# A change to a kernel

A Trainium2 kernel in raw Bass. Each change is traced through the code before it is run; then its result is given, and at the end why.

## The inputs

The reference program's inputs, by name, type and shape:

~~~text
L0_attn_x: float32 [4, 256, 256]
L0_attn_Wq: float32 [256, 256]
L0_attn_bq: float32 [256]
L0_attn_Wk: float32 [256, 256]
L0_attn_bk: float32 [256]
L0_attn_Wv: float32 [256, 256]
L0_attn_bv: float32 [256]
L0_attn_Wo: float32 [256, 256]
L0_attn_bo: float32 [256]
L0_ffn_router_weight: float32 [64, 256]
L0_ffn_gate_up_proj: float32 [64, 256, 192]
L0_ffn_down_proj: float32 [64, 96, 256]
L0_c: float32 [4, 256]
L0_wmod: float32 [256, 1536]
~~~

## The kernel

This version passes the check below. Parts that the changes do not touch are left out, as marked.

~~~python
import concourse.bass as bass
from concourse import mybir
from contextlib import ExitStack
def adaln_moe_program(nc, x, wqkvT, bias, woT, routerT, gate_up, down, cond, wmod,
                      rope, consts, token_ids, out):
    FP32, BF16, FP16 = mybir.dt.float32, mybir.dt.bfloat16, mybir.dt.float16
    I32, U32 = mybir.dt.int32, mybir.dt.uint32
    ACT, ALU, AX = mybir.ActivationFunctionType, mybir.AluOpType, mybir.AxisListType
    B, S, H = x.shape
    P = 128
    TPB = S // P
    HC = H // P
    NH = 16
    D = H // NH
    E, _, GU = gate_up.shape
    I = GU // 2
    K = 8
    CAP = 128
    TOK = B * S
    SLOTS = E * CAP
    ROW = H + 4
    NACC = 4
    ACCROWS = TOK + CAP
    EW = HC * (GU + 1) + H
    EARLY = 32
    GRP = 8
    SCALE = 1.0 / float(D) ** 0.5
    EPS = 1e-5
    FAR = -3.0e38
    BIGSLOT = 2 * SLOTS
    slot_rows = nc.dram_tensor("slot_rows", [SLOTS, ROW], FP32, kind="Internal").ap()
    sums = [nc.dram_tensor(f"sum{a}", [ACCROWS, H], FP32, kind="Internal").ap() for a in range(NACC)]
    BY_POOL = 1
    LAST = GRP
    mod_dram = nc.dram_tensor("mod_rows", [B, 6 * H], FP32, kind="Internal").ap()
    ctx = ExitStack()
    with ctx:
        def sb(name, shape, dt=FP32):
            return ctx.enter_context(nc.sbuf_tensor(name, shape, dt))
        def sem(name):
            return ctx.enter_context(nc.semaphore(name))
        arena = sb("arena", [P, E * EW])
# ... lines 43 to 51 left out
        NXE = 8
# ... lines 53 to 79 left out
        SC = TPB * S - P
# ... lines 81 to 97 left out
        h2T = scratch([HC, S])
        mod_sb = scratch([6 * H], parts=B)
        before = region(arena, EARLY * EW, EARLY * EW + 2 * 4 * SC)
        wmod_sb = before([HC, 6 * H])
        at = EARLY * EW + 2 * 4 * SC + TPB * NH * 32
        before = region(arena, at, at + NH * S)
        bias_p = before([3, P], BF16, parts=4 * H // P)
        at += NH * S // 2 + HC * S + TPB * H + (TPB + 1) * 2 * H + TPB * NH * 4 * D
        before = region(arena, at, at + 8 * H)
        bias_f = before([2, P], parts=4 * H // P)
        at += 2 * 512
        before = region(arena, at, at + 4 * H)
        mod_t = before([2, 2, H], parts=B)
        early = region(stage, 0, stage.shape[1])
        rope_sb = sb("rope_sb", [P, TPB, 2, D])
# ... lines 113 to 123 left out
        condT = sb("condT", [P, 4, HC, B])
        modT = sb("modT", [P, 4, B])
        stats = sb("stats", [P, B * TPB, 6])
        mv1 = sb("mv1", [P, B * TPB, 2])
# ... lines 128 to 145 left out
        bank = [ctx.enter_context(nc.psum_tensor(f"bank{i}", [P, 512], FP32)) for i in range(8)]
        bank16 = [b[:, :].bitcast(FP16) for b in bank]
        bankb = [b[:, :].bitcast(BF16) for b in bank]
        s_c = sem("consts_loaded")
        s_m = sem("wmod_loaded")
        s_x0 = sem("first_x_loaded")
        s_x = sem("x_loaded")
        s_w2 = sem("wo_and_router_loaded")
        s_w = sem("attn_weights_loaded")
        s_bias = sem("bias_loaded")
        s_b3 = sem("bias3_moved")
        s_md = sem("mod_stored")
        s_mb = sem("mod_broadcast")
        s_ew = sem("early_experts_loaded")
        s_lw = [sem(f"late_experts_loaded{n}") for n in range(3)]
        s_fill = sem("slots_filled")
        s_zero = sem("zero_row_ready")
        vch = sem("vector_chain")
        ach = sem("scalar_chain")
        gch = sem("gpsimd_chain")
        g_csts = sem("consts_converted")
        g_zv = sem("v_zeroed")
        s_ct = sem("cond_loaded")
        s_m0 = sem("wmod_front_loaded")
        a_tanh = sem("tanh_cond")
        v_silu = sem("silu_ready")
        p_mod = sem("mod_in_banks")
        a_mod = sem("mod_rows_copied")
        v_mod = sem("mod_ready")
        p_modT = sem("modT_in_bank")
        v_modT = sem("modT_ready")
        g_bias = sem("bias_split")
        v_var1 = sem("variance1_ready")
        a_rs1 = sem("rstd1_guess")
        v_xn = sem("xn_ready")
        p_xnT = sem("xnT_in_bank")
        a_h1T = sem("h1T_ready")
        p_qkv = sem("qkv_in_banks")
        v_rope = sem("rope_ready")
        a_hi = sem("high_parts_ready")
        v_split = sem("split_ready")
        a_vaug = sem("v_ready")
        p_qkT = sem("qkT_in_banks")
        v_qT = sem("qT_ready")
        a_kT = sem("kT_ready")
        p_s1 = sem("scores_for_max")
        v_max = sem("max_taken")
        v_neg = sem("neg_max_split")
        p_negT = sem("neg_max_T")
        a_negT = sem("neg_max_T_ready")
        p_s2 = sem("scoresT_in_bank")
        a_exp = sem("probs_ready")
        p_pv = sem("pv_done")
        a_att = sem("att_copied")
        p_attq = sem("att_token_major")
        v_att = sem("att_normalised")
        p_attT = sem("attT_in_bank")
        a_attT = sem("attT_ready")
        p_o = sem("o_proj_done")
# ... lines 205 to 242 left out
        def sum_of(e):
            return e % NACC if e < E - LAST else e % 2
        def adds_before(e, a):
            return sum(1 for n in range(e) if sum_of(n) == a)
        ALL = range(TPB)
        chunks = [(g, 0, 4, 0) for g in range(4)] + [(g, i0, 2, 1) for g in range(4) for i0 in (0, 2)]
        def back_bank(what, alt):
            return bank[{"attT": (6, 3), "o": (7, 1), "h2T": (0, 2), "router": (7, 1)}[what][alt]]
        def tiles(ts):
            return slice(ts[0], ts[-1] + 1)
        def rope_part(t, n):
            return (rope1[:, t, n * H:(n + 1) * H].rearrange("p (h o d) -> p h o d", h=NH, o=1)
                    .broadcast_to([P, NH, 2, D]))
        block = ctx.enter_context(nc.Block())
        def linker(eng, chain):
            n = [0]
            def link(ins):
                n[0] += 1
                ins.then_inc(chain, 1)
                eng.wait_ge(chain, n[0])
            def clear():
                eng.sem_clear(chain)
                n[0] = 0
            return link, clear
        @block.sync
        def _(sp):
# ... lines 269 to 271 left out
            sp.dma_start(bias_f[:, 0, :], bias).then_inc(s_bias, 16)
            sp.dma_start(x_sb[:, 0:TPB, :], xr[:, 0:TPB, :]).then_inc(s_x0, 16)
            sp.dma_start(wmod_sb[:, :, 0:2 * H], wm[:, :, 0:2 * H]).then_inc(s_m0, 16)
            sp.dma_start(cst[:, :], consts).then_inc(s_c, 16)
            sp.dma_start(tok[:, :], token_ids).then_inc(s_c, 16)
            sp.dma_start(rope_sb[:, :, :, :], rope.rearrange("(t p) a d -> p t a d", p=P)).then_inc(s_c, 16)
            sp.wait_ge(g_bias, 1)
            for third in range(3):
                sp.dma_start(bias3[third:third + 1, :].rearrange("c (k n) -> c k n", n=P),
                             bias_p[:, third, :]).then_inc(s_b3, 16)
            sp.dma_start(wqkv_sb, wqkvT.rearrange("(k p) n -> p k n", p=P)).then_inc(s_w, 16)
            sp.dma_start(x_sb[:, TPB:, :], xr[:, TPB:, :]).then_inc(s_x, 16)
            sp.dma_start(wmod_sb[:, :, 2 * H:], wm[:, :, 2 * H:]).then_inc(s_m, 16)
            sp.dma_start(wo_sb, woT.rearrange("(k p) n -> p k n", p=P)).then_inc(s_w2, 16)
            sp.dma_start(router_sb[:, :, :], routerT.rearrange("(k p) n -> p k n", p=P)).then_inc(s_w2, 16)
            def load_experts(e0, n, s):
                some = bass.ds(e0, n)
                for k in range(HC):
                    sp.dma_start(expert_w[:, some, k * (GU + 1):k * (GU + 1) + GU],
                                 gate_up[some, k * P:(k + 1) * P, :].rearrange("e p f -> p e f")).then_inc(s, 16)
                sp.dma_start(expert_w[0:I, some, HC * (GU + 1):EW],
                             down[some, :, :].rearrange("e i h -> i e h")).then_inc(s, 16)
            sp.wait_ge(s_zero, 1)
            def fill_slots(n):
                sp.dma_start(slot_rows[n * 1024:(n + 1) * 1024, :].rearrange("(e c) r -> c e r", c=CAP),
                             zero_row[:, None, :].broadcast_to([P, 8, ROW])).then_inc(s_fill, 16)
            for n in range(2):
                fill_slots(n)
            sp.wait_ge(v_mod, 1)
            sp.dma_start(mod_dram[:, 2 * H:], mod_sb[:, 2 * H:]).then_inc(s_md, 16)
            sp.wait_ge(s_md, 16)
            sp.dma_start(modB, mod_dram[None, :, 2 * H:5 * H].broadcast_to([P, B, 3 * H])).then_inc(s_mb, 16)
            sp.dma_start(gbB[:, :, :], mod_dram[None, :, 5 * H:6 * H].broadcast_to([P, B, H])).then_inc(s_mb, 16)
            for n in range(2, 8):
                fill_slots(n)
            for a in range(NACC):
                sp.dma_start(sums[a].rearrange("(n p) h -> p n h", p=P),
                             zero_row[:, None, 0:H].broadcast_to([P, ACCROWS // P, H])).then_inc(s_fill, 16)
            for e0 in range(0, EARLY, GRP):
                load_experts(e0, GRP, s_ew)
            sp.wait_ge(v_slot, B * TPB)
            load_experts(EARLY, GRP, s_lw[0])
            sp.wait_ge(g_scat, 16 * K * B * TPB)
            def load_slots(i, j, first):
                e = GRP * i + j
                if not first:
                    sp.wait_ge(v_meta, e - GRP + 1)
                    sp.wait_ge(p_xeT, e - GRP + 1)
                sp.dma_start(xe[:, j, :], slot_rows.rearrange("(e c) r -> c e r", c=CAP)[:, e, :]).then_inc(xe_ld[j], 16)
            for j in range(GRP):
                load_slots(0, j, True)
            def load_eight(i, s, first_expert, every):
                for j in range(GRP):
                    load_slots(i, j, False)
                    if s is not None and j % every == 0:
                        load_experts(first_expert + 2 * j // every, 2, s)
            load_eight(1, s_lw[1], EARLY + GRP, 2)
# ... lines 329 to 346 left out
            sp.wait_ge(s_out, 16 * B)
        @block.gpsimd
        def _(pool):
            link, clear = linker(pool, gch)
            nc.gpsimd.memset(ones3, 1.0)
            pool.wait_ge(s_bias, 16)
            link(nc.gpsimd.tensor_copy(bias_p[:, 0, :], bias_f[:, 0, :]))
            link(nc.gpsimd.tensor_tensor(bias_f[:, 1, :], bias_f[:, 0, :], bias_p[:, 0, :], ALU.subtract))
            link(nc.gpsimd.tensor_copy(bias_p[:, 1, :], bias_f[:, 1, :]))
            link(nc.gpsimd.tensor_tensor(bias_f[:, 0, :], bias_f[:, 1, :], bias_p[:, 1, :], ALU.subtract))
            nc.gpsimd.tensor_copy(bias_p[:, 2, :], bias_f[:, 0, :]).then_inc(g_bias, 1)
            link(nc.gpsimd.memset(zero_row[:, :], 0.0))
            pool.wait_ge(s_c, 48)
            nc.gpsimd.tensor_copy(zero_row[:, H + 2:H + 3].bitcast(I32), tok[:, B * TPB:B * TPB + 1]).then_inc(s_zero, 1)
            def fresh_rows(b):
                nc.gpsimd.memset(rows[:, :, H + 3:H + 4], 0.0)
                nc.gpsimd.tensor_copy(rows[:, :, H + 2:H + 3].bitcast(I32),
                                      tok[:, TPB * b:TPB * (b + 1)].rearrange("p (t o) -> p t o", o=1)).then_inc(g_free, 1)
            fresh_rows(0)
            nc.gpsimd.tensor_copy(ident16, ident)
            nc.gpsimd.memset(v_aug, 0.0).then_inc(g_zv, 1)
            pool.wait_ge(g_zv, 1)
            nc.gpsimd.memset(v_aug[:, :, :, D:D + 1], 1.0)
            nc.gpsimd.tensor_copy(identb, ident)
            nc.gpsimd.tensor_copy(maskb, cst[:, P:2 * P]).then_inc(g_csts, 1)
            nc.gpsimd.tensor_copy(maskTb, cst[:, 2 * P:3 * P])
            nc.gpsimd.tensor_copy(prefixb, cst[:, 3 * P:4 * P])
            nc.gpsimd.tensor_copy(pickb[:, :, :], cst[:, 4 * P:4 * P + NH, None].broadcast_to([P, NH, P])).then_inc(g_csts, 1)
            pool.wait_ge(s_w2, 32)
            def router_columns(e0, e1):
                for k in range(HC):
                    c = k * (GU + 1) + GU
                    nc.gpsimd.tensor_copy(expert_w[:, e0:e1, c:c + 1],
                                          router_sb[:, k, e0:e1].rearrange("p (e o) -> p e o", o=1)).then_inc(g_rcol, 1)
            router_columns(0, EARLY)
            pool.wait_ge(s_fill, 16 * (8 + NACC))
            def scatter(b):
                src, idx = rows, slot_idx
                pool.wait_ge(g_free, b + 1)
                if b < B - 1:
                    pool.wait_ge(v_slot, TPB * (b + 1))
                    nc.gpsimd.tensor_copy(sent_idx[:, :, :], slot_idx[:, :, :])
                    nc.gpsimd.tensor_copy(sent[:, :, :], rows[:, :, :]).then_inc(g_sent, 1)
                    pool.wait_ge(g_sent, b + 1)
                    fresh_rows(b + 1)
                    src, idx = sent, sent_idx
                for t in range(TPB):
                    pool.wait_ge(v_slot, TPB * b + t + 1)
                    for k in range(K):
                        pool.indirect_dma_start(
                            slot_rows, bass.IndirectOffsetOnAxis(ap=idx[:, t, k:k + 1], axis=0),
                            src[:, t, :], None, bounds_check=SLOTS - 1, oob_is_err=False).then_inc(g_scat, 16)
            for b in range(B):
                scatter(b)
                pool.wait_ge(g_scat, 16 * K * (b + 1) * TPB)
            router_columns(EARLY, E)
            def add_expert(e):
                a, j = sum_of(e), e % GRP
                pool.wait_ge(v_ye, e + 1)
                if adds_before(e, a):
                    pool.wait_ge(added[a], 16 * adds_before(e, a))
                pool.indirect_dma_start(
                    sums[a], bass.IndirectOffsetOnAxis(ap=meta[:, j, 2:3].bitcast(U32), axis=0),
                    ye[:, j % NACC, :], None, bounds_check=ACCROWS - 1, oob_is_err=True,
                    compute_op=ALU.add).then_inc(added[a], 16)
            for e in range(E):
                add_expert(e)
            ts = slice(TPB * BY_POOL, TPB * BY_POOL + TPB)
            s0, s1 = part[:, 0, BY_POOL, 0, :, :], part[:, 0, BY_POOL, 1, :, :]
            gb = gbB[:, BY_POOL:BY_POOL + 1, :].broadcast_to([P, TPB, H])
            pool.wait_ge(v_pair, 1)
            pool.wait_ge(sum_ld[0][BY_POOL], 32)
            clear()
            link(nc.gpsimd.tensor_tensor(s0, s0, s1, ALU.add))
            link(nc.gpsimd.tensor_tensor(s0, s0, gb, ALU.mult))
            nc.gpsimd.tensor_tensor(x_sb[:, ts, :], x_sb[:, ts, :], s0, ALU.add).then_inc(g_out, 1)
        @block.scalar
        def _(act):
            link, clear = linker(act, ach)
            act.wait_ge(s_ct, 16)
            nc.scalar.activation(condT[:, 1, :, :], condT[:, 0, :, :], ACT.Tanh, scale=0.5).then_inc(a_tanh, 1)
            nc.scalar.preload_act_table_set("natural_log_exp_and_others")
            def rstd_guess(rs):
                link(nc.scalar.activation(rs[:, 1, :], rs[:, 0, :], ACT.Ln))
                return nc.scalar.activation(rs[:, 2, :], rs[:, 1, :], ACT.Exp, scale=-0.5)
            act.wait_ge(v_var1, 1)
            rstd_guess(rs1[:, :, 0:TPB]).then_inc(a_rs1, 1)
            act.wait_ge(v_modT, 1)
            def front(it):
                act.wait_ge(p_xnT, it + 1)
                for k in range(HC):
                    nc.scalar.activation(h1T[:, k, :], bank[3][:, k * S:(k + 1) * S], ACT.Identity,
                                         bias=modT[:, k, bass.ts(it, 1)], scale=modT[:, 2 + k, bass.ts(it, 1)]).then_inc(a_h1T, 1)
            def high(it, t):
                act.wait_ge(v_rope, TPB * it + t + 1)
                nc.scalar.activation(q_split[:, t, :, 0:2, :], rope_part(t, 0), ACT.Copy).then_inc(a_hi, 1)
                nc.scalar.activation(k_split[:, t, :, 0::2, :], rope_part(t, 1), ACT.Copy).then_inc(a_hi, 1)
            def softmax(b, it):
                n = 0
                for g in range(4):
                    if g >= 2:
                        act.wait_ge(p_pv, 4 * b + g - 1)
                    for part in range(3):
                        act.wait_ge(p_s2, 12 * b + n + 1)
                        dst = probT[:, g % 2, part * 512:(part + 1) * 512]
                        nc.scalar.activation(dst, bank[4 + n % 3][:, :], ACT.Exp, scale=SCALE).then_inc(a_exp, 1)
                        n += 1
                    if it is not None and g in (1, 2):
                        high(it, g - 1)
                    if g >= 2:
                        half = g - 2
                        act.wait_ge(p_pv, 4 * b + 2 * half + 2)
                        nc.scalar.activation(att_sb[:, half, :], bank[7][:, :], ACT.Copy).then_inc(a_att, 1)
            def v_copy(it):
                act.wait_ge(p_qkv, TPB * (it + 1))
                nc.scalar.activation(v_aug[:, :, :, 0:D], bank[3][:, :].rearrange("p (t h d) -> p t h d", t=TPB, h=NH),
                                     ACT.Copy).then_inc(a_vaug, 1)
            def k_copy(it, t):
                act.wait_ge(p_qkT, 4 * it + 2 * t + 2)
                src = bank16[(0, 3)[t]].rearrange("p (g q) -> p g q", q=P)
                nc.scalar.activation(kT[:, :, t * P:(t + 1) * P], src, ACT.Copy).then_inc(a_kT, 1)
            def att_copy(ts, n, alt):
                act.wait_ge(p_attT, n)
                q = slice(ts[0] * P, (ts[-1] + 1) * P)
                nc.scalar.activation(attT[:, :, q], back_bank("attT", alt)[:, :].rearrange("p (k q) -> p k q", k=HC)[:, :, q],
                                     ACT.Copy).then_inc(a_attT, 1)
            def rstd(ts, n):
                act.wait_ge(v_x2, n)
                rstd_guess(rs2[:, :, tiles(ts)]).then_inc(a_rs2, 1)
            def h2_copy(ts, n, alt):
                act.wait_ge(p_h2T, n)
                q = slice(ts[0] * P, (ts[-1] + 1) * P)
                nc.scalar.activation(h2T[:, :, q], back_bank("h2T", alt)[:, :].rearrange("p (k q) -> p k q", k=HC)[:, :, q],
                                     ACT.Copy).then_inc(a_h2T, 1)
            def exp_sums(ts, n):
                act.wait_ge(v_top, n)
                for t in ts:
                    nc.scalar.activation(exp8[:, t, :], top8[:, t, :], ACT.Exp, bias=rows[:, t, H:H + 1],
                                         accum_out=sum8[:, t:t + 1]).then_inc(a_sum, 1)
            def negs(it):
                act.wait_ge(p_negT, it + 1)
                nc.scalar.activation(negT, bankb[0][:, 0:S], ACT.Copy).then_inc(a_negT, 1)
            front(0)
            act.wait_ge(v_var1, 2)
            rstd_guess(rs1[:, :, TPB:2 * TPB]).then_inc(a_rs1, 1)
            high(0, 0)
            high(0, 1)
            act.wait_ge(p_mod, 1)
            for n in range(1, 3):
                nc.scalar.activation(mod_sb[:, n * 512:(n + 1) * 512], bank[5 + n][0:B, :], ACT.Copy).then_inc(a_mod, 1)
            act.wait_ge(g_csts, 1)
            v_copy(0)
            k_copy(0, 0)
            k_copy(0, 1)
            front(1)
            act.wait_ge(v_var1, 3)
            rstd_guess(rs1[:, :, 2 * TPB:]).then_inc(a_rs1, 1)
            negs(0)
            def one_round(it, more):
                softmax(it - 1, it)
                v_copy(it)
                k_copy(it, 0)
                att_copy(ALL, it, 0)
                k_copy(it, 1)
                if more:
                    front(it + 1)
                rstd(ALL, it)
                h2_copy(ALL, it, 0)
                exp_sums(ALL, it)
                negs(it)
            with act.Fori(1, B - 1) as it:
                clear()
                one_round(it, True)
            clear()
            one_round(B - 1, False)
            softmax(B - 1, None)
            for t in ALL:
                att_copy((t,), B + t, t)
            rstd((0,), B)
            h2_copy((0,), B, 0)
            rstd((1,), B + 1)
            exp_sums((0,), B)
            h2_copy((1,), B + 1, 1)
            exp_sums((1,), B + 1)
            nc.scalar.preload_act_table_set("exp_and_others")
            def expert_steps(i, j, first, last):
# ... lines 533 to 563 left out
        def _(pe):
            mm = nc.tensor.matmul
            def keep_warm(n, idle=bank[0]):
                for _ in range(n):
                    mm(idle[:, :], onesb, onesb[:, None, :].broadcast_to([P, 4, P]), start=True, stop=True)
# ... lines 569 to 579 left out
            def mod_rows():
                pe.wait_ge(s_m, 16)
                for n in range(1, 3):
                    for k in range(HC):
                        last = mm(bank[5 + n][0:B, :], condT[:, 3, k, :], wmod_sb[:, k, n * 512:(n + 1) * 512],
                                  start=k == 0, stop=k == HC - 1)
                last.then_inc(p_mod, 1)
            def front(it):
                if not isinstance(it, int) or it > 0:
                    pe.wait_ge(a_kT, TPB * it)
                pe.wait_ge(v_xn, it + 1)
                for t in range(TPB):
                    for k in range(HC):
                        last = nc.tensor.transpose(bank[3][:, k * S + t * P:k * S + (t + 1) * P],
                                                   xn[:, t, k * P:(k + 1) * P], ident)
                last.then_inc(p_xnT, 1)
            def qkv(it, t, what=(0, 1)):
                pe.wait_ge(a_h1T, HC * (it + 1))
                for n in what:
                    dst, c0, c1 = ((bank[1 + t][:, :], 0, 2 * H), (bank[3][:, t * H:(t + 1) * H], 2 * H, 3 * H))[n]
                    for k in range(HC):
                        mm(dst, h1T[:, k, t * P:(t + 1) * P], wqkv_sb[:, k, c0:c1], start=k == 0, stop=False)
                    last = mm(dst, ones3, bias3[:, c0:c1], start=False, stop=True)
                if 1 in what:
                    last.then_inc(p_qkv, 1)
            def split_transposes(it, t):
                pe.wait_ge(v_split, TPB * it + t + 1)
                if t == 1:
                    pe.wait_ge(a_vaug, it + 1)
                for src, bk in ((q_split, (1, 2)[t]), (k_split, (0, 3)[t])):
                    flat = src[:, t, :, :, :].rearrange("p h a c -> p (h a c)")
                    for g in range(NH // 2):
                        last = nc.tensor.transpose(bank16[bk][:, g * P:(g + 1) * P], flat[:, g * P:(g + 1) * P], ident16)
                    last.then_inc(p_qkT, 1)
            def scores_for_max(it, n0, n1, b):
                for n in range(n0, n1):
                    g, i0, nh, qt = chunks[n]
                    if n in (0, 4):
                        pe.wait_ge(v_qT, TPB * it + qt + 1)
                        pe.wait_ge(a_kT, TPB * it + qt + 1)
                    r = slice(row0[g], row0[g] + 64)
                    heads = groups[g][i0:i0 + nh]
                    bk = bank[4 + n % 3]
                    if n >= 3:
                        pe.wait_ge(v_max, 12 * it + n - 2)
                    elif b is None and n == 2:
                        pe.wait_ge(v_mod, 1)
                    w = (qt + 1) * P
                    view = bk[:, 0:len(heads) * w].rearrange("p (h k) -> p h k", k=w)
                    mm(view[:, :, w - P:w], identb, maskb[:, None, :].broadcast_to([P, len(heads), P]),
                       start=True, stop=False, skip_group_check=True)
                    for i, h in enumerate(heads):
                        last = mm(view[:, i, :], qT[r, h // 2, qt * P:(qt + 1) * P], kT[r, h // 2, 0:w],
                                  start=False, stop=i == len(heads) - 1, skip_group_check=True)
                    last.then_inc(p_s1, 1)
            def neg_transposes(it):
                pe.wait_ge(v_neg, it + 1)
                for t in range(TPB):
                    last = nc.tensor.transpose(bankb[0][:, t * P:(t + 1) * P],
                                               neg2[:, t, :, :, :].rearrange("p a c h -> p (a c h)"), identb)
                last.then_inc(p_negT, 1)
            def attend(b):
                pe.wait_ge(a_negT, b + 1)
                n = 0
                def pv(g):
                    if g == 0:
                        pe.wait_ge(v_rank, b + 1)
                    pe.wait_ge(a_exp, 12 * b + 3 * g + 3)
                    if g == 2:
                        pe.wait_ge(a_att, 2 * b + 1)
                    for kt in range(TPB):
                        for i, h in enumerate(groups[g]):
                            c = (g % 2) * S
                            src = (probT[:, g % 2, i * S:(i + 1) * S] if kt == 0 else
                                   probT[:, g % 2, 4 * S + i * P:4 * S + (i + 1) * P])
# ... lines 655 to 678 left out
            def att_transposes(b):
                pe.wait_ge(a_att, 2 * b + 2)
                for t in range(TPB):
                    for g in range(4):
                        last = nc.tensor.transpose(bank[4 + t][:, g * P:(g + 1) * P],
                                                   att_sb[:, g // 2, (g % 2) * S + t * P:(g % 2) * S + (t + 1) * P], ident)
                    last.then_inc(p_attq, 1)
            def out_transposes(b, ts, alt):
                for t in ts:
                    pe.wait_ge(v_att, TPB * b + t + 1)
                    for k in range(HC):
                        last = nc.tensor.transpose(back_bank("attT", alt)[:, k * S + t * P:k * S + (t + 1) * P],
                                                   att_tok[:, t, k * P:(k + 1) * P], ident)
                last.then_inc(p_attT, 1)
            def o_proj(ts, n, alt):
                pe.wait_ge(a_attT, n)
                for t in ts:
                    dst = back_bank("o", alt)[:, t * H:(t + 1) * H]
                    for k in range(HC):
                        mm(dst, attT[:, k, t * P:(t + 1) * P], wo_sb[:, k, :], start=k == 0, stop=False)
                    last = mm(dst, ones3, bias3[:, 3 * H:4 * H], start=False, stop=True)
                last.then_inc(p_o, 1)
            def h2_transposes(ts, n, alt):
                pe.wait_ge(v_h2, n)
                for t in ts:
                    for k in range(HC):
                        last = nc.tensor.transpose(back_bank("h2T", alt)[:, k * S + t * P:k * S + (t + 1) * P],
                                                   rows[:, t, k * P:(k + 1) * P], ident)
                last.then_inc(p_h2T, 1)
            def router(ts, n, alt):
                pe.wait_ge(a_h2T, n)
                for t in ts:
                    for k in range(HC):
                        last = mm(back_bank("router", alt)[:, t * E:(t + 1) * E], h2T[:, k, t * P:(t + 1) * P],
                                  router_sb[:, k, :], start=k == 0, stop=k == HC - 1)
                last.then_inc(p_log, 1)
            def ranks(ts, n, alt):
                pe.wait_ge(v_sel, n)
                for t in ts:
                    dst = back_bank("router", alt)[:, 256 + t * E:256 + (t + 1) * E]
                    mm(dst, prefixb, sel[:, t, :], start=True, stop=False)
                    last = mm(dst, onesb, seen[:, t, :], start=False, stop=True)
                last.then_inc(p_cum, 1)
            def one_round(it, more):
                b = it - 1
                attend(b)
                split_transposes(it, 0)
                att_transposes(b)
                split_transposes(it, 1)
                out_transposes(b, ALL, 0)
                scores_for_max(it, 0, 2, b)
                o_proj(ALL, it, 0)
                scores_for_max(it, 2, 5, b)
                if more:
                    front(it + 1)
                    keep_warm(4)
                    qkv(it + 1, 0)
                else:
                    keep_warm(12)
                scores_for_max(it, 5, 7, b)
                keep_warm(2)
                h2_transposes(ALL, it, 0)
                scores_for_max(it, 7, 8, b)
                router(ALL, it, 0)
                scores_for_max(it, 8, 11, b)
                if more:
                    qkv(it + 1, 1, (0,))
                else:
                    keep_warm(6)
                ranks(ALL, it, 0)
                scores_for_max(it, 11, 12, b)
                if more:
                    qkv(it + 1, 1, (1,))
                keep_warm(4 if more else 8)
                neg_transposes(it)
                keep_warm(3, bank[4])
            front(0)
            keep_warm(10)
            pe.wait_ge(s_w, 16)
            pe.wait_ge(s_b3, 48)
            qkv(0, 0)
            qkv(0, 1)
            mod_rows()
            keep_warm(4)
            pe.wait_ge(s_w2, 32)
            pe.wait_ge(g_csts, 1)
            split_transposes(0, 0)
            split_transposes(0, 1)
            scores_for_max(0, 0, 3, None)
            front(1)
            scores_for_max(0, 3, 6, None)
            qkv(1, 0)
            scores_for_max(0, 6, 12, None)
            qkv(1, 1)
            pe.wait_ge(g_csts, 2)
            neg_transposes(0)
            with pe.Fori(1, B - 1) as it:
                one_round(it, True)
            one_round(B - 1, False)
            attend(B - 1)
            att_transposes(B - 1)
            for t in ALL:
                out_transposes(B - 1, (t,), t)
                o_proj((t,), B + t, t)
            for t in ALL:
                keep_warm(4)
                h2_transposes((t,), B + t, t)
                router((t,), B + t, t)
                ranks((t,), B + t, t)
            pe.wait_ge(v_slot, TPB * B)
            pe.wait_ge(g_scat, 16 * K * B * TPB)
            keep_warm(7)
            pe.wait_ge(g_rcol, HC)
            pe.wait_ge(s_ew, 16 * 3 * EARLY // GRP)
            def expert_steps(i, j, first, last_):
                s = GRP * i + j
                if not last_:
                    pe.wait_ge(xe_ld[j], 16 * i + 16)
                    if not (first and j < 2):
                        pe.wait_ge(a_xeT, s - 1)
                    for k in range(HC):
# ... lines 800 to 837 left out
            with pe.Fori(EARLY // GRP + half, E // GRP) as i:
                for j in range(GRP):
                    expert_steps(i, j, False, False)
            for j in range(3):
                expert_steps(E // GRP, j, False, True)
        @block.vector
        def _(dve):
            link, clear = linker(dve, vch)
            V = nc.vector
            V.memset(onesb, 1.0).then_inc(v_ones, 1)
            dve.wait_ge(a_tanh, 1)
            link(V.scalar_tensor_tensor(condT[:, 2, :, :], condT[:, 1, :, :], 1.0, condT[:, 0, :, :], ALU.add, ALU.mult))
            V.tensor_scalar(condT[:, 3, :, :], condT[:, 2, :, :], 0.5, None, ALU.mult).then_inc(v_silu, 1)
            def statistics(n0, n1):
                for n in range(n0, n1):
                    link(V.bn_stats(stats[:, n, :], x_sb[:, n, :]))
                for n in range(n0, n1):
                    link(V.bn_aggr(mv1[:, n, :], stats[:, n, :]))
                V.tensor_scalar(rs1[:, 0, n0:n1], mv1[:, n0:n1, 1], EPS, None, ALU.add).then_inc(v_var1, 1)
            def refine(rs):
                link(V.scalar_tensor_tensor(rs[:, 1, :], rs[:, 2, :], -0.5, rs[:, 2, :], ALU.mult, ALU.mult))
                link(V.tensor_tensor(rs[:, 1, :], rs[:, 1, :], rs[:, 0, :], ALU.mult))
                link(V.scalar_tensor_tensor(rs[:, 3, :], rs[:, 1, :], 1.5, rs[:, 2, :], ALU.add, ALU.mult))
            dve.wait_ge(s_x0, 16)
            statistics(0, TPB)
            dve.wait_ge(p_modT, 1)
            modv = bank[4][:, 0:4 * B].rearrange("p (n b) -> p n b", b=B)
            link(V.tensor_copy(modT[:, 0:2, :], modv[:, 0:2, :]))
            V.tensor_scalar(modT[:, 2:4, :], modv[:, 2:4, :], 1.0, None, ALU.add).then_inc(v_modT, 1)
            dve.wait_ge(a_rs1, 1)
            refine(rs1[:, :, 0:TPB])
            def modulation_rows():
                dve.wait_ge(a_mod, 2)
                link(V.tensor_scalar(mod_sb[:, 4 * H:5 * H], mod_sb[:, 4 * H:5 * H], 1.0, None, ALU.add))
                g = mod_sb[:, 2 * H:].rearrange("p (n h) -> p n h", h=H)[:, 0::3, :]
                link(V.tensor_scalar(mod_t[:, 0, :, :], g, 0.0, 2.0, ALU.is_ge, ALU.mult))
                link(V.tensor_scalar(mod_t[:, 0, :, :], mod_t[:, 0, :, :], 1.0, None, ALU.subtract))
                link(V.scalar_tensor_tensor(mod_t[:, 1, :, :], g, -1.0, g, ALU.mult, ALU.max))
                V.scalar_tensor_tensor(g, mod_t[:, 1, :, :], 0.25, mod_t[:, 0, :, :], ALU.max, ALU.mult).then_inc(v_mod, 1)
            def normalise(it):
                for t in range(TPB):
                    n = TPB * it + t
                    ins = V.tensor_scalar(xn[:, t, :], x_sb[:, n, :], mv1[:, n, 0:1], rs1[:, 3, bass.ts(n, 1)],
                                          ALU.subtract, ALU.mult)
                    if t == TPB - 1:
                        ins.then_inc(v_xn, 1)
                    else:
                        link(ins)
            def rope_tile(it, t):
                dve.wait_ge(p_qkv, TPB * it + t + 1)
                qk = bank[1 + t][:, :]
                pairs = qk.rearrange("p (m i two) -> p m i two", i=D // 2, two=2)
                r2 = rope2.rearrange("p (m i two) -> p m i two", i=D // 2, two=2)
                heads = 2 * NH
                cos = rope_sb[:, t, 0, None, :].broadcast_to([P, heads, D])
                sin = rope_sb[:, t, 1, :].rearrange("p (i two) -> p i two", two=2)
                link(V.tensor_tensor(rope1[:, t, :].rearrange("p (m d) -> p m d", d=D),
                                     qk.rearrange("p (m d) -> p m d", d=D), cos, ALU.mult))
                for o in range(2):
                    link(V.tensor_tensor(r2[:, :, :, o], pairs[:, :, :, 1 - o],
                                         sin[:, None, :, o].broadcast_to([P, heads, D // 2]), ALU.mult))
                V.tensor_tensor(rope1[:, t, :], rope1[:, t, :], rope2, ALU.add).then_inc(v_rope, 1)
                dve.wait_ge(v_rope, TPB * it + t + 1)
            def low(it, t):
                dve.wait_ge(a_hi, 2 * (TPB * it + t + 1))
                link(V.tensor_tensor(q_split[:, t, :, 2:4, :], rope_part(t, 0), q_split[:, t, :, 0:2, :], ALU.subtract))
                V.tensor_tensor(k_split[:, t, :, 1::2, :], rope_part(t, 1), k_split[:, t, :, 0::2, :],
                                ALU.subtract).then_inc(v_split, 1)
            def q_copy(it, t):
                dve.wait_ge(p_qkT, 4 * it + 2 * t + 1)
                src = bank16[(1, 2)[t]].rearrange("p (g q) -> p g q", q=P)
                V.tensor_copy(qT[:, :, t * P:(t + 1) * P], src).then_inc(v_qT, 1)
            def maxima(it, n0, n1):
                for n in range(n0, n1):
                    g, i0, nh, qt = chunks[n]
                    par, half = g // 2, g % 2
                    dve.wait_ge(p_s1, 12 * it + n + 1)
                    w = (qt + 1) * P
                    src = bank[4 + n % 3][:, 0:nh * w].rearrange("p (h k) -> p h k", k=w)
                    h0 = par + 8 * half + 2 * i0
                    V.tensor_reduce(rmax[:, qt, h0:h0 + 2 * nh - 1:2], src, AX.X, ALU.max).then_inc(v_max, 1)
            def split_maxima(it):
                dve.wait_ge(v_max, 12 * (it + 1))
                neg = negr[:, :, None, :].broadcast_to([P, TPB, 2, NH])
                link(V.tensor_scalar(negr[:, :, :], rmax[:, :, :], -1.0, None, ALU.mult))
                link(V.tensor_copy(neg2[:, :, :, 0, :], neg))
                V.tensor_tensor(neg2[:, :, :, 1, :], neg, neg2[:, :, :, 0, :], ALU.subtract).then_inc(v_neg, 1)
            def attention_out(b):
                for t in range(TPB):
                    dve.wait_ge(p_attq, TPB * b + t + 1)
                    src = bank[4 + t][:, :].rearrange("p (m c) -> p m c", c=32)
                    link(V.reciprocal(rden[:, t, :], src[:, :, D]))
                    dst = att_tok[:, t, :].rearrange("p (m par d) -> p par m d", par=2, d=D)
                    V.tensor_tensor(dst, src[:, :, 0:D].rearrange("p (par m) d -> p par m d", par=2),
                                    rden[:, t, :].rearrange("p (par m o) -> p par m o", par=2, o=1).broadcast_to([P, 2, NH // 2, D]),
                                    ALU.mult).then_inc(v_att, 1)
            def residual(b, ts, n, alt):
                dve.wait_ge(p_o, n)
# ... lines 936 to 938 left out
                link(V.tensor_tensor(r2[:, for_all, :], back_bank("o", alt)[:, :].rearrange("p (t h) -> p t h", t=TPB)[:, for_all, :],
                                     mrow(b, 0, ts), ALU.mult))
                link(V.tensor_tensor(xb, xb, r2[:, for_all, :], ALU.add))
                for t in ts:
                    link(V.bn_stats(stats[:, t, :], x_sb[:, TPB * b + t, :]))
                for t in ts:
                    link(V.bn_aggr(mv2[:, t, :], stats[:, t, :]))
                V.tensor_scalar(rs2[:, 0, for_all], mv2[:, for_all, 1], EPS, None, ALU.add).then_inc(v_x2, 1)
            def hidden_rows(b, ts, n):
                a = tiles(ts)
                dve.wait_ge(g_free, b + 1)
                dve.wait_ge(a_rs2, n)
                refine(rs2[:, :, a])
                for t in ts:
                    link(V.tensor_scalar(r2[:, t, :], x_sb[:, TPB * b + t, :], mv2[:, t, 0:1], rs2[:, 3, t:t + 1],
                                         ALU.subtract, ALU.mult))
                link(V.tensor_tensor(r2[:, a, :], r2[:, a, :], mrow(b, 2, ts), ALU.mult))
                V.tensor_tensor(rows[:, a, 0:H], r2[:, a, :], mrow(b, 1, ts), ALU.add).then_inc(v_h2, 1)
            def picks(ts, n, alt):
                a = tiles(ts)
                dve.wait_ge(p_log, n)
                link(V.tensor_copy(logit[:, a, :], back_bank("router", alt)[:, 0:TPB * E].rearrange("p (t e) -> p t e", t=TPB)[:, a, :]))
                for t in ts:
                    link(V.max(top8[:, t, :], logit[:, t, :]))
                V.tensor_scalar(rows[:, a, H:H + 1], top8[:, a, 0:1], -1.0, None, ALU.mult).then_inc(v_top, 1)
                for t in ts:
                    link(V.match_replace(logit_rep[:, t, :], top8[:, t, :], logit[:, t, :], FAR))
                last = V.tensor_tensor(sel[:, a, :], logit[:, a, :], logit_rep[:, a, :], ALU.not_equal)
                for t in ts:
                    if t + 1 < TPB:
                        link(last)
                        last = V.tensor_tensor(seen[:, t + 1, :], seen[:, t, :], sel[:, t, :], ALU.add)
                last.then_inc(v_sel, 1)
                dve.wait_ge(v_sel, n)
            def slots(b, ts, n, alt):
                a = tiles(ts)
                dve.wait_ge(p_cum, n)
                rank = back_bank("router", alt)[:, 256:256 + TPB * E].rearrange("p (t e) -> p t e", t=TPB)[:, a, :]
                link(V.scalar_tensor_tensor(code[:, 0, a, :], rank, float(CAP), sel[:, a, :], ALU.is_le, ALU.mult))
                base = cst[:, None, 4 * P + NH:4 * P + NH + E].broadcast_to([P, len(ts), E])
                V.scalar_tensor_tensor(code[:, 1, a, :], rank, -1.0, base, ALU.mult, ALU.add).then_inc(v_rank, 1)
                dve.wait_ge(v_rank, n + 1)
                link(V.tensor_tensor(code[:, 0, a, :], code[:, 0, a, :], code[:, 1, a, :], ALU.mult))
                if len(ts) == TPB:
                    link(V.tensor_tensor(seen[:, 0, :], seen[:, TPB - 1, :], sel[:, TPB - 1, :], ALU.add))
                for t in ts:
                    link(V.max(code8[:, t, :], code[:, 0, t, :]))
                dve.wait_ge(a_sum, TPB * b + ts[-1] + 1)
                link(V.reciprocal(rows[:, a, H + 1], sum8[:, a]))
                for t in ts:
                    V.tensor_scalar(slot_idx[:, t, :], code8[:, t, :], -1.0, float(BIGSLOT), ALU.mult, ALU.add).then_inc(v_slot, 1)
            def n_chain():
                return chain_count[0]
            chain_count = [0]
            plain_link, plain_clear = link, clear
            def link(ins):
                chain_count[0] += 1
                plain_link(ins)
            def clear():
                chain_count[0] = 0
                plain_clear()
            r2 = rope2.rearrange("p (t h) -> p t h", t=TPB)
            def mrow(b, n, ts):
                return modB[:, bass.ts(b, 1), n * H:(n + 1) * H].broadcast_to([P, len(ts), H])
            normalise(0)
            V.memset(seen[:, :, :], 0.0).then_inc(v_rank, 1)
            dve.wait_ge(v_rank, 1)
            link(V.memset(neg2[:, :, :, :, :], 0.0))
            dve.wait_ge(s_c, 48)
            dve.wait_ge(s_x, 16)
            statistics(TPB, 2 * TPB)
            dve.wait_ge(a_rs1, 2)
            refine(rs1[:, :, TPB:2 * TPB])
            rope_tile(0, 0)
            rope_tile(0, 1)
            low(0, 0)
            low(0, 1)
            normalise(1)
            q_copy(0, 0)
            q_copy(0, 1)
            maxima(0, 0, 2)
            modulation_rows()
            maxima(0, 2, 6)
            statistics(2 * TPB, B * TPB)
            maxima(0, 6, 12)
            dve.wait_ge(a_rs1, 3)
            refine(rs1[:, :, 2 * TPB:])
            split_maxima(0)
            def one_round(it, more):
                b = it - 1
                rope_tile(it, 0)
                rope_tile(it, 1)
                low(it, 0)
                low(it, 1)
                if more:
                    normalise(it + 1)
                q_copy(it, 0)
                attention_out(b)
                q_copy(it, 1)
                maxima(it, 0, 2)
                residual(b, ALL, it, 0)
                maxima(it, 2, 4)
                hidden_rows(b, ALL, it)
                maxima(it, 4, 8)
                picks(ALL, it, 0)
                maxima(it, 8, 12)
                split_maxima(it)
                slots(b, ALL, it, 0)
            with dve.Fori(1, B - 1) as it:
                clear()
                one_round(it, True)
            clear()
            one_round(B - 1, False)
            clear()
            attention_out(B - 1)
            residual(B - 1, (0,), B, 0)
# ... lines 1055 to 1061 left out
            def expert_steps(i, j, first, last_):
# ... lines 1063 to 1068 left out
                if not (first and j < 1) and not (last_ and j > 0):
# ... lines 1070 to 1072 left out
                    if not (first and j < 3):
                        dve.wait_ge(p_hidT, s - 2)
                    link(V.scalar_tensor_tensor(hid0[:, q % 2, :], tanhg[:, q % 2, :], 1.0, gu[:, 0:I], ALU.add, ALU.mult))
                    V.scalar_tensor_tensor(hid[:, q % 2, :], hid0[:, q % 2, :], 0.5, gu[:, I:GU],
                                           ALU.mult, ALU.mult).then_inc(v_hid, 1)
                if not (first and j < 3):
                    q = (j - 3) % GRP
# ... lines 1080 to 1087 left out
                    V.tensor_scalar(ye[:, q % NACC, :], bank[6 + q % 2][:, 0:H], gatew[:, q:q + 1], meta[:, q, 1:2],
                                    ALU.mult, ALU.mult).then_inc(v_ye, 1)
            clear()
            for j in range(GRP):
                expert_steps(0, j, True, False)
            with dve.Fori(1, E // GRP - 1) as i:
                clear()
                for j in range(GRP):
                    expert_steps(i, j, False, False)
            clear()
            def gated(b, pair):
                dve.wait_ge(sum_ld[pair][b], 32)
                ts = slice(TPB * b, TPB * b + TPB)
                s0, s1 = part[:, pair, b, 0, :, :], part[:, pair, b, 1, :, :]
                link(V.tensor_tensor(s0, s0, s1, ALU.add))
                link(V.tensor_tensor(s0, s0, gbB[:, b:b + 1, :].broadcast_to([P, TPB, H]), ALU.mult))
                return V.tensor_tensor(x_sb[:, ts, :], x_sb[:, ts, :], s0, ALU.add)
            for j in range(GRP):
                expert_steps(E // GRP - 1, j, False, False)
# ... lines 1107 to 1115 left out
def kernel(**inputs):
# ... lines 1117 to 1121 left out
    B, S, H = a["attn_x"].shape
    D, P, E, CAP = 16, 128, a["ffn_router_weight"].shape[0], 128
# ... lines 1124 to 1155 left out
    args = [nc.dram_tensor(f"in_{n}", v.shape, mybir.dt.from_np(v.dtype), kind="ExternalInput").ap()
            for n, v in arrays.items()]
    args.append(nc.dram_tensor("out_y", (B, S, H), mybir.dt.float32, kind="ExternalOutput").ap())
# ... lines 1159 to 1162 left out
~~~

## The check

Each version is built for the chip and then run in the instruction-level simulator with its race detector on. The run must end, and the outputs must be finite and agree with the reference within bounds. A version can fail by a data race, a semaphore race, a deadlock, NaN or inf, wrong values, a read of memory that it has not written, or a refusal by the build. The simulator fills memory that was never written with NaN and refuses most reads of bytes that still belong to an earlier tile. The race detector takes semaphore waits and drains, with what follows from them, as order. Queue order serves between TensorE's matmuls and transposes, except in the row-tile case below; on another engine it does not order a compute instruction's write after an earlier compute instruction's read, whatever the distance. It also counts as data races, when nothing orders them, two engines on one PSUM bank and 32-partition quadrant, reads included; two matmuls from different row tiles of one tiling mode into one bank and quadrant; and two Pool instructions in which different Q7 cores both read or both write the same 16 partitions, the cores being counted from each operand's start partition. A wait on an engine's compute instruction covers its earlier compute instructions. Most reads of SBUF or PSUM bytes last written under another tensor's name are refused, padding included.

## Change 1, to the kernel above

~~~diff
--- before.py
+++ after.py
@@ -499,9 +499,9 @@
             k_copy(0, 0)
             k_copy(0, 1)
             front(1)
+            negs(0)
             act.wait_ge(v_var1, 3)
             rstd_guess(rs1[:, :, 2 * TPB:]).then_inc(a_rs1, 1)
-            negs(0)
             def one_round(it, more):
                 softmax(it - 1, it)
                 v_copy(it)
@@ -623,7 +623,7 @@
                     if n >= 3:
                         pe.wait_ge(v_max, 12 * it + n - 2)
                     elif b is None and n == 2:
-                        pe.wait_ge(v_mod, 1)
+                        pe.wait_ge(a_mod, 2)
                     w = (qt + 1) * P
                     view = bk[:, 0:len(heads) * w].rearrange("p (h k) -> p h k", k=w)
                     mm(view[:, :, w - P:w], identb, maskb[:, None, :].broadcast_to([P, len(heads), P]),
@@ -1016,14 +1016,14 @@
             normalise(1)
             q_copy(0, 0)
             q_copy(0, 1)
-            maxima(0, 0, 2)
+            maxima(0, 0, 4)
             modulation_rows()
-            maxima(0, 2, 6)
+            maxima(0, 4, 6)
+            maxima(0, 6, 12)
+            split_maxima(0)
             statistics(2 * TPB, B * TPB)
-            maxima(0, 6, 12)
             dve.wait_ge(a_rs1, 3)
             refine(rs1[:, :, 2 * TPB:])
-            split_maxima(0)
             def one_round(it, more):
                 b = it - 1
                 rope_tile(it, 0)
~~~

### Trace

1. Diff, in order.
- ScalarE prologue: `negs(0)` (bank 0, `negT`, `p_negT`, `a_negT`) moves ahead of the `v_var1` 3 wait and third `rstd_guess`.
- TensorE chunk n=2 of the first scores (bank 6) waits `a_mod` 2, not `v_mod` 1.
- VectorE prologue: maxima 0..3 precede `modulation_rows()`; 4..11 and `split_maxima(0)` precede `statistics(2 * TPB, B * TPB)`, the `a_rs1` 3 wait and `refine`.

2. Does `a_mod` 2 free bank 6? `mod_rows` writes `bank[5 + n]` for n=1,2, that is banks 6 and 7. ScalarE copies both after `p_mod` 1, each with `.then_inc(a_mod, 1)`. Value 2 therefore means both reads completed. VectorE reads only `mod_sb` in `modulation_rows`, never bank 6. `maxima(0, 2)` reads bank 6 after `p_s1` 3, which follows the new wait. No two engines meet on the bank.

3. Can the VectorE order stall TensorE? Chunks 0,1,2 use banks 4,5,6. Chunk 2 needs `a_mod` 2; ScalarE needs `p_mod`, issued earlier on TensorE. TensorE `front(1)` needs `a_kT` 2 and `v_xn` 2; `normalise(1)` stands before all maxima. Chunk 3 needs `v_max` 1 and raises `p_s1` to 4, which `maxima(0, 3)` awaits. `modulation_rows` then needs `a_mod` 2, already reached. Chunk 4 needs `v_qT` 2 and `a_kT` 2, both produced before the maxima or on ScalarE before `front(1)`. It proceeds.

4. Chunks 5..11: chunk n needs `v_max` n-2, for example chunk 7 needs 5 and chunk 11 needs 9. VectorE gives these in order after `modulation_rows`. `qkv(1, 0)` needs `a_h1T` 4, from ScalarE `front(1)`, which still precedes `negs(0)`. `split_maxima(0)` needs `v_max` 12 and gives `v_neg` 1; `neg_transposes(0)` gives `p_negT` 1; `negs(0)` completes. VectorE statistics need no TensorE result and give `v_var1` 3; ScalarE then gives `a_rs1` 3. The chain has no cycle.

5. Did the dropped `v_mod` wait order anything else? The last op of `modulation_rows` reads `mod_t` and `mod_sb` and is not linked. Arena bytes of `mod_t` are reused by later scratch tensors, and queue order does not order a later VectorE write after an earlier read. Maximum 4 comes after that op on VectorE, and chunk 7 on TensorE waits `v_max` 5. VectorE itself waits `v_max` 12 in `split_maxima`. A wait on a compute instruction covers its engine's earlier compute instructions, so round-1 writers on VectorE, and ScalarE through `p_negT`, stand behind the read.

6. One window remains: ScalarE `front(1)` writes `h1T` after chunk 2, formerly behind `v_mod`. Does `mod_t` share bytes with `h1T`? The tenant declarations are left out. The offset sum `HC * S + TPB * H + (TPB + 1) * 2 * H + TPB * NH * 4 * D` skips sizes that fit `h1T`, `xn`, the two rope buffers and the splits. The remaining 8H words fit `att_sb`, `att_tok` and `attT`, all written in round 1. No printed line shows an overlap with `h1T`; the exact tenant stays unseen.

7. SP still waits `v_mod` before storing `mod_sb` and broadcasting `modB`. That point is now later on VectorE, so every order it carried is kept. `residual` is partly left out, but the s_mb path is untouched.

8. Are the statistics ready in time? `statistics(4, B * TPB)` reads `x_sb` after `s_x` 16, already waited. It writes `stats`, `mv1` and `rs1` columns from 4 up; `normalise(1)` reads columns 2 and 3, so nothing collides. `refine` waits `a_rs1` 3, and each of its ops is linked. `normalise(2)` in round 1 reads column 4 afterwards, with values complete.

9. Chain clears: VectorE now ends the prologue with linked ops whose waits are already satisfied when `clear()` runs. ScalarE ends with an `Exp` that raises `a_rs1`, while its linked `Ln` was waited. Neither `sem_clear` meets a pending increment.

10. Bank 0: `negs(0)` reads after `p_negT` 1. TensorE next enters `attend(0)`, which starts with `pe.wait_ge(a_negT, b + 1)`, before `split_transposes(1, 0)` writes bank 0. `negT` has no earlier reader, and `negr`/`neg2` keep their order: the reuse at it=1 follows `p_s1` values that TensorE raises after waiting `v_neg` 1.

11. The riskiest new access is the chunk 2 write to bank 6 without `v_mod`; `pe.wait_ge(a_mod, 2)` closes it. The remaining doubt is the unprinted tenant under `mod_t`. Numbers are unchanged by the moves, and every wait is reachable. The forecast is a pass.

Verdict before the run: it passes the check (chance of passing: 86 in 100).

### Result

The version passed the check.

## Why change 1 passed

A near version failed with a data race:

~~~text
RaceCondition: Single-core race (core 0)
WRITE(arena) without proper synchronization with prior op READ(arena) which is Pool instruction #31, but this WRITE is only synchronized with Pool instructions through #23.
Prior Instruction I-476 :  PL TensorTensor wait:S[gpsimd_chain]>=4 out=[dt.float32@arena_set+39488:[[41088, 4], [768, 2], [1, 256]]] in=[dt.float32@arena_set+32832:[[41088, 4], [1, 512]], dt.float32@arena_set+32320:[[41088, 4], [1, 512]]] op=AluOpType.mult  update:S[mod_ready]++1
[cut]
~~~

From that version to this one (the hunks that bear on the fault; 3 others are left out):

~~~diff
--- before.py
+++ after.py
@@ -298,5 +298,5 @@
             for n in range(2):
                 fill_slots(n)
-            sp.wait_ge(g_mod, 1)
+            sp.wait_ge(v_mod, 1)
             sp.dma_start(mod_dram[:, 2 * H:], mod_sb[:, 2 * H:]).then_inc(s_md, 16)
             sp.wait_ge(s_md, 16)
@@ -380,14 +380,4 @@
                                           router_sb[:, k, e0:e1].rearrange("p (e o) -> p e o", o=1)).then_inc(g_rcol, 1)
             router_columns(0, EARLY)
-            pool.wait_ge(a_mod, 2)
-            clear()
-            nc.gpsimd.tensor_scalar(mod_sb[:, 4 * H:5 * H], mod_sb[:, 4 * H:5 * H], 1.0, None, ALU.add)
-            g = mod_sb[:, 2 * H:].rearrange("p (n h) -> p n h", h=H)[:, 0::3, :]
-            sign, size = mod_t[:, 0, :, :], mod_t[:, 1, :, :]
-            link(nc.gpsimd.tensor_scalar(sign, g, 0.0, 2.0, ALU.is_ge, ALU.mult))
-            link(nc.gpsimd.tensor_scalar(sign, sign, 1.0, None, ALU.subtract))
-            link(nc.gpsimd.tensor_tensor(size, g, sign, ALU.mult))
-            link(nc.gpsimd.tensor_scalar(size, size, 0.25, None, ALU.max))
-            nc.gpsimd.tensor_tensor(g, size, sign, ALU.mult).then_inc(g_mod, 1)
             pool.wait_ge(s_fill, 16 * (8 + NACC))
             def scatter(b):
@@ -875,7 +864,15 @@
             modv = bank[4][:, 0:4 * B].rearrange("p (n b) -> p n b", b=B)
             link(V.tensor_copy(modT[:, 0:2, :], modv[:, 0:2, :]))
-            V.tensor_scalar(modT[:, 2:4, :], modv[:, 2:4, :], 1.0, None, ALU.add).then_inc(g_modT, 1)
+            V.tensor_scalar(modT[:, 2:4, :], modv[:, 2:4, :], 1.0, None, ALU.add).then_inc(v_modT, 1)
             dve.wait_ge(a_rs1, 1)
             refine(rs1[:, :, 0:TPB])
+            def modulation_rows():
+                dve.wait_ge(a_mod, 2)
+                link(V.tensor_scalar(mod_sb[:, 4 * H:5 * H], mod_sb[:, 4 * H:5 * H], 1.0, None, ALU.add))
+                g = mod_sb[:, 2 * H:].rearrange("p (n h) -> p n h", h=H)[:, 0::3, :]
+                link(V.tensor_scalar(mod_t[:, 0, :, :], g, 0.0, 2.0, ALU.is_ge, ALU.mult))
+                link(V.tensor_scalar(mod_t[:, 0, :, :], mod_t[:, 0, :, :], 1.0, None, ALU.subtract))
+                link(V.scalar_tensor_tensor(mod_t[:, 1, :, :], g, -1.0, g, ALU.mult, ALU.max))
+                V.scalar_tensor_tensor(g, mod_t[:, 1, :, :], 0.25, mod_t[:, 0, :, :], ALU.max, ALU.mult).then_inc(v_mod, 1)
             def normalise(it):
                 for t in range(TPB):
@@ -1021,4 +1018,5 @@
             q_copy(0, 1)
             maxima(0, 0, 4)
+            modulation_rows()
             maxima(0, 4, 6)
             maxima(0, 6, 12)
~~~

Dropping `pe.wait_ge(v_mod, 1)` removes TensorE's direct wait for the last operation of `modulation_rows()`. That operation reads both halves of `mod_t`, arena words that later tensors probably reuse. What covers it is its place on VectorE: `modulation_rows()` stands before `maxima(0, 4, 6)`. Every `v_max` of 5 or more therefore covers it. Chunk 7 waits for 5, chunk 11 for 9, and `split_maxima(0)` makes VectorE wait for 12 before any round-1 write.

The near version did this work on Pool. Its last TensorTensor, I-476, reads offsets 32832 and 32320, which are `size` and `sign` of `mod_t`, and raises `mod_ready`. In the lines shown only SP waited for `mod_ready`, so a later arena write was ordered with Pool only through #23, not #31. The message is cut before the writer; it is likely one of the round-1 attention tensors. The rule that a wait on an engine's compute instruction covers its earlier compute instructions comes from the stated check; the missing order comes from the message. Bank 6 is separate: `pe.wait_ge(a_mod, 2)` follows both ScalarE copies.

On a chip. No chip run of this version is shown, and a pass in the simulator leaves that open.

The trace in hindsight. The forecast was right, and step 5 decided it. Step 2, "VectorE reads only `mod_sb` in `modulation_rows`", is false: it reads `mod_t` too. Step 4, "VectorE gives these in order after `modulation_rows`", is false for chunks 5 and 6: they need `v_max` 3 and 4, given by `maxima(0, 0, 4)` before it. Step 5, "reads `mod_t` and `mod_sb`", is false: the last operation reads only `mod_t` and writes `mod_sb`. Step 11, "The riskiest new access is the chunk 2 write to bank 6", is false: the near run broke on reuse of `mod_t`. Step 5 assumed later tenants of those words and step 6 inferred them from the printed offset sum, since their declarations are left out; the pass settles for the checker that no unordered overlap remains.

To carry over. When a direct wait on a scratch buffer's last reader, a compute instruction, is dropped, find a later compute instruction's increment on that reader's own engine that the next writers of those bytes wait for, and recheck this if the work moves to another engine.
